# Cross-engine ordering around the B/C projection buffer, the recurrence key inputs and the third layer norm's statistics in the pipelined tower kernel

A Trainium2 kernel in raw Bass, reviewed for correctness before it was run.

## The reference

~~~python
import numpy as np
import jax
import jax.numpy as jnp
def _softmax(x, axis=-1):
    return jax.nn.softmax(x, axis=axis)
def _gelu(x):
    return jax.nn.gelu(x, approximate=True)
def _silu(x):
    return jax.nn.silu(x)
def _sigmoid(x):
    return jax.nn.sigmoid(x)
def _layernorm(x, axis=-1, eps=1e-05):
    m = jnp.mean(x, axis=axis, keepdims=True)
    v = jnp.var(x, axis=axis, keepdims=True)
    return (x - m) / jnp.sqrt(v + eps)
def _scatter_add(tgt, idx, src, axis=0):
    return tgt.at[idx].add(src)
def _segment_sum(src, seg, n):
    return jax.ops.segment_sum(src, seg, n)
kernel_name = 'mk_lm_tower_d1_tok_ids1024_r4_bd6b4f'
def setup_inputs(seed: int=0):
    np.random.seed(seed)
    _w = jnp.asarray
    def _rec_inputs():
        import jax
        import jax.numpy as jnp
        _rk = jax.random.key(seed)
        x = jax.random.randint(jax.random.fold_in(_rk, 1), (64, 128), 0, 50257, jnp.int32)
        return x
    x = _rec_inputs()
    def _L0_tok_setup():
        import jax, jax.numpy as jnp
        import numpy as np
        TIER_BITS = [16, 8, 6, 4]
        def quantize_ste(x, bits):
            if bits >= 16:
                return x
            max_val = float(2 ** (bits - 1) - 1)
            scale = jnp.maximum(jnp.max(jnp.abs(x)), 1e-08) / max_val
            x_q = jnp.clip(jnp.round(x / scale), -max_val, max_val) * scale
            return x + jax.lax.stop_gradient(x_q - x)
        key = jax.random.key(seed)
        ks = jax.random.split(key, 6)
        dim = 256
        sizes = [64, 512 - 64, 4096 - 512, 50257 - 4096]
        tws = [jax.random.normal(ks[i], (sizes[i], dim), dtype=jnp.float32) * 0.02 for i in range(4)]
        input_ids = jax.random.randint(ks[4], (8, 512), 0, 50257, dtype=jnp.int64)
        return {'input_ids': input_ids, 'tw0': tws[0], 'tw1': tws[1], 'tw2': tws[2], 'tw3': tws[3], 'ts0': jnp.ones((1, dim), jnp.float32) * 0.1, 'ts1': jnp.ones((1, dim), jnp.float32) * 0.1, 'ts2': jnp.ones((1, dim), jnp.float32) * 0.1, 'ts3': jnp.ones((1, dim), jnp.float32) * 0.1}
    _L0_tok_all = _L0_tok_setup()
    _L0_tok_in = {k: v for k, v in _L0_tok_all.items() if k in ('tw0', 'tw1', 'tw2', 'tw3', 'ts0', 'ts1', 'ts2', 'ts3')}
    del _L0_tok_all
    def _L0_attn_setup():
        import jax, jax.numpy as jnp
        import numpy as np
        B_, L_, D_ = (2, 1024, 256)
        E_ = 2
        DIN = E_ * D_
        P_ = 64
        H_ = DIN // P_
        N_ = 16
        K_ = 4
        DPROJ = 2 * DIN + 2 * N_ + H_
        CONVD = DIN + 2 * N_
        def rms(x, w, eps=1e-06):
            return x * jax.lax.rsqrt(jnp.mean(x * x, -1, keepdims=True) + eps) * w
        def mixer(x, in_proj_w, conv_w, conv_b, A_param, dt_bias, D_skip, out_proj_w, out_proj_b):
            b, l, _ = x.shape
            proj = x @ in_proj_w.T
            zgate, u, Bc, Cc, dt = jnp.split(proj, [DIN, 2 * DIN, 2 * DIN + N_, 2 * DIN + 2 * N_], axis=-1)
            xBC = jnp.concatenate([u, Bc, Cc], -1)
            xt = jnp.pad(xBC.transpose(0, 2, 1), ((0, 0), (0, 0), (K_ - 1, 0)))
            conv = jax.lax.conv_general_dilated(xt, conv_w, (1,), 'VALID', feature_group_count=CONVD, dimension_numbers=('NCH', 'OIH', 'NCH'))
            xBC = jax.nn.silu(conv.transpose(0, 2, 1) + conv_b)
            u, Bc, Cc = jnp.split(xBC, [DIN, DIN + N_], axis=-1)
            Bc = Bc * jax.lax.rsqrt(jnp.sum(Bc * Bc, -1, keepdims=True) + 1e-06)
            Cc = Cc * jax.lax.rsqrt(jnp.sum(Cc * Cc, -1, keepdims=True) + 1e-06)
            dt = jax.nn.softplus(dt + dt_bias)
            A = jax.nn.relu(A_param)[None, :, None, :]
            uh = u.reshape(b, l, H_, P_)
            def step(carry, inp):
                z, y = carry
                dt_t, B_t, C_t, u_t = inp
                d = dt_t[:, :, None, None]
                Bu = u_t[..., None] * B_t[:, None, None, :]
                z = (z + d * (Bu - A * y)) / (1.0 + d * d * A)
                y = y + d * z
                out = jnp.einsum('bhpn,bn->bhp', y, C_t)
                return ((z, y), out)
            z0 = jnp.zeros((b, H_, P_, N_), x.dtype)
            seq = (dt.transpose(1, 0, 2), Bc.transpose(1, 0, 2), Cc.transpose(1, 0, 2), uh.transpose(1, 0, 2, 3))
            _, ys = jax.lax.scan(step, (z0, jnp.zeros_like(z0)), seq)
            yout = ys.transpose(1, 0, 2, 3) + D_skip[None, None, :, None] * uh
            yout = yout.reshape(b, l, DIN) * jax.nn.silu(zgate)
            return yout @ out_proj_w.T + out_proj_b
        def block_forward(x, norm1_w, in_proj_w, conv_w, conv_b, A_param, dt_bias, D_skip, out_proj_w, out_proj_b, norm2_w, fc1_w, fc1_b, fc2_w, fc2_b):
            x = x + mixer(rms(x, norm1_w), in_proj_w, conv_w, conv_b, A_param, dt_bias, D_skip, out_proj_w, out_proj_b)
            h = rms(x, norm2_w)
            h = jax.nn.gelu(h @ fc1_w.T + fc1_b, approximate=True)
            return x + h @ fc2_w.T + fc2_b
        key = jax.random.key(seed)
        ks = jax.random.split(key, 16)
        s = lambda i, shape, sc=1.0: jax.random.normal(ks[i], shape, jnp.float32) * sc
        return dict(x=s(0, (B_, L_, D_)), norm1_w=jnp.ones((D_,), jnp.float32), in_proj_w=s(1, (DPROJ, D_), D_ ** (-0.5)), conv_w=s(2, (CONVD, 1, K_), 0.3), conv_b=jnp.zeros((CONVD,), jnp.float32), A_param=jax.random.uniform(ks[3], (H_, N_), jnp.float32), dt_bias=s(4, (H_,), 0.2) - 3.0, D_skip=s(5, (H_,), 0.1) + 1.0, out_proj_w=s(6, (D_, DIN), DIN ** (-0.5)), out_proj_b=jnp.zeros((D_,), jnp.float32), norm2_w=jnp.ones((D_,), jnp.float32), fc1_w=s(7, (4 * D_, D_), D_ ** (-0.5)), fc1_b=jnp.zeros((4 * D_,), jnp.float32), fc2_w=s(8, (D_, 4 * D_), (4 * D_) ** (-0.5)), fc2_b=jnp.zeros((D_,), jnp.float32))
    _L0_attn_all = _L0_attn_setup()
    _L0_attn_in = {k: v for k, v in _L0_attn_all.items() if k in ('norm1_w', 'in_proj_w', 'conv_w', 'conv_b', 'A_param', 'dt_bias', 'D_skip', 'out_proj_w', 'out_proj_b', 'norm2_w', 'fc1_w', 'fc1_b', 'fc2_w', 'fc2_b')}
    del _L0_attn_all
    def _L0_ffn_setup():
        import jax, jax.numpy as jnp
        import numpy as np
        EPS = 1e-05
        key = jax.random.key(seed)
        kx, kw, kb = jax.random.split(key, 3)
        B, S, K, N = (8, 2048, 256, 256)
        x = jax.random.normal(kx, (B, S, K), dtype=jnp.float32)
        W = jax.random.normal(kw, (N, K), dtype=jnp.float32) * 0.02
        weight_scale = jnp.maximum(jnp.max(jnp.abs(W), axis=1, keepdims=True) / 127.0, EPS)
        weight_int8 = jnp.clip(jnp.round(W / weight_scale), -128, 127).astype(jnp.int8)
        bias = jax.random.normal(kb, (N,), dtype=jnp.float32) * 0.01
        return {'x': x, 'weight_int8': weight_int8, 'weight_scale': weight_scale, 'bias': bias}
    _L0_ffn_all = _L0_ffn_setup()
    _L0_ffn_in = {k: v for k, v in _L0_ffn_all.items() if k in ('weight_int8', 'weight_scale', 'bias')}
    del _L0_ffn_all
    return {'x': x, 'L0_tok_tw0': _L0_tok_in['tw0'], 'L0_tok_tw1': _L0_tok_in['tw1'], 'L0_tok_tw2': _L0_tok_in['tw2'], 'L0_tok_tw3': _L0_tok_in['tw3'], 'L0_tok_ts0': _L0_tok_in['ts0'], 'L0_tok_ts1': _L0_tok_in['ts1'], 'L0_tok_ts2': _L0_tok_in['ts2'], 'L0_tok_ts3': _L0_tok_in['ts3'], 'L0_attn_norm1_w': _L0_attn_in['norm1_w'], 'L0_attn_in_proj_w': _L0_attn_in['in_proj_w'], 'L0_attn_conv_w': _L0_attn_in['conv_w'], 'L0_attn_conv_b': _L0_attn_in['conv_b'], 'L0_attn_A_param': _L0_attn_in['A_param'], 'L0_attn_dt_bias': _L0_attn_in['dt_bias'], 'L0_attn_D_skip': _L0_attn_in['D_skip'], 'L0_attn_out_proj_w': _L0_attn_in['out_proj_w'], 'L0_attn_out_proj_b': _L0_attn_in['out_proj_b'], 'L0_attn_norm2_w': _L0_attn_in['norm2_w'], 'L0_attn_fc1_w': _L0_attn_in['fc1_w'], 'L0_attn_fc1_b': _L0_attn_in['fc1_b'], 'L0_attn_fc2_w': _L0_attn_in['fc2_w'], 'L0_attn_fc2_b': _L0_attn_in['fc2_b'], 'L0_ffn_weight_int8': _L0_ffn_in['weight_int8'], 'L0_ffn_weight_scale': _L0_ffn_in['weight_scale'], 'L0_ffn_bias': _L0_ffn_in['bias']}
def reference(x, L0_tok_tw0, L0_tok_tw1, L0_tok_tw2, L0_tok_tw3, L0_tok_ts0, L0_tok_ts1, L0_tok_ts2, L0_tok_ts3, L0_attn_norm1_w, L0_attn_in_proj_w, L0_attn_conv_w, L0_attn_conv_b, L0_attn_A_param, L0_attn_dt_bias, L0_attn_D_skip, L0_attn_out_proj_w, L0_attn_out_proj_b, L0_attn_norm2_w, L0_attn_fc1_w, L0_attn_fc1_b, L0_attn_fc2_w, L0_attn_fc2_b, L0_ffn_weight_int8, L0_ffn_weight_scale, L0_ffn_bias):
    import jax
    import jax.numpy as jnp
    def _L0_tok_ref(input_ids, tw0, tw1, tw2, tw3, ts0, ts1, ts2, ts3):
        import jax, jax.numpy as jnp
        import numpy as np
        TIER_BITS = [16, 8, 6, 4]
        def quantize_ste(x, bits):
            if bits >= 16:
                return x
            max_val = float(2 ** (bits - 1) - 1)
            scale = jnp.maximum(jnp.max(jnp.abs(x)), 1e-08) / max_val
            x_q = jnp.clip(jnp.round(x / scale), -max_val, max_val) * scale
            return x + jax.lax.stop_gradient(x_q - x)
        tws = [tw0, tw1, tw2, tw3]
        tss = [ts0, ts1, ts2, ts3]
        table = jnp.concatenate([quantize_ste(tws[i] * tss[i], TIER_BITS[i]) for i in range(4)], axis=0)
        return jnp.take(table, input_ids, axis=0)
    def _L0_attn_ref(x, norm1_w, in_proj_w, conv_w, conv_b, A_param, dt_bias, D_skip, out_proj_w, out_proj_b, norm2_w, fc1_w, fc1_b, fc2_w, fc2_b):
        import jax, jax.numpy as jnp
        import numpy as np
        B_, L_, D_ = (2, 1024, 256)
        E_ = 2
        DIN = E_ * D_
        P_ = 64
        H_ = DIN // P_
        N_ = 16
        K_ = 4
        DPROJ = 2 * DIN + 2 * N_ + H_
        CONVD = DIN + 2 * N_
        def rms(x, w, eps=1e-06):
            return x * jax.lax.rsqrt(jnp.mean(x * x, -1, keepdims=True) + eps) * w
        def mixer(x, in_proj_w, conv_w, conv_b, A_param, dt_bias, D_skip, out_proj_w, out_proj_b):
            b, l, _ = x.shape
            proj = x @ in_proj_w.T
            zgate, u, Bc, Cc, dt = jnp.split(proj, [DIN, 2 * DIN, 2 * DIN + N_, 2 * DIN + 2 * N_], axis=-1)
            xBC = jnp.concatenate([u, Bc, Cc], -1)
            xt = jnp.pad(xBC.transpose(0, 2, 1), ((0, 0), (0, 0), (K_ - 1, 0)))
            conv = jax.lax.conv_general_dilated(xt, conv_w, (1,), 'VALID', feature_group_count=CONVD, dimension_numbers=('NCH', 'OIH', 'NCH'))
            xBC = jax.nn.silu(conv.transpose(0, 2, 1) + conv_b)
            u, Bc, Cc = jnp.split(xBC, [DIN, DIN + N_], axis=-1)
            Bc = Bc * jax.lax.rsqrt(jnp.sum(Bc * Bc, -1, keepdims=True) + 1e-06)
            Cc = Cc * jax.lax.rsqrt(jnp.sum(Cc * Cc, -1, keepdims=True) + 1e-06)
            dt = jax.nn.softplus(dt + dt_bias)
            A = jax.nn.relu(A_param)[None, :, None, :]
            uh = u.reshape(b, l, H_, P_)
            def step(carry, inp):
                z, y = carry
                dt_t, B_t, C_t, u_t = inp
                d = dt_t[:, :, None, None]
                Bu = u_t[..., None] * B_t[:, None, None, :]
                z = (z + d * (Bu - A * y)) / (1.0 + d * d * A)
                y = y + d * z
                out = jnp.einsum('bhpn,bn->bhp', y, C_t)
                return ((z, y), out)
            z0 = jnp.zeros((b, H_, P_, N_), x.dtype)
            seq = (dt.transpose(1, 0, 2), Bc.transpose(1, 0, 2), Cc.transpose(1, 0, 2), uh.transpose(1, 0, 2, 3))
            _, ys = jax.lax.scan(step, (z0, jnp.zeros_like(z0)), seq)
            yout = ys.transpose(1, 0, 2, 3) + D_skip[None, None, :, None] * uh
            yout = yout.reshape(b, l, DIN) * jax.nn.silu(zgate)
            return yout @ out_proj_w.T + out_proj_b
        def block_forward(x, norm1_w, in_proj_w, conv_w, conv_b, A_param, dt_bias, D_skip, out_proj_w, out_proj_b, norm2_w, fc1_w, fc1_b, fc2_w, fc2_b):
            x = x + mixer(rms(x, norm1_w), in_proj_w, conv_w, conv_b, A_param, dt_bias, D_skip, out_proj_w, out_proj_b)
            h = rms(x, norm2_w)
            h = jax.nn.gelu(h @ fc1_w.T + fc1_b, approximate=True)
            return x + h @ fc2_w.T + fc2_b
        return block_forward(x, norm1_w, in_proj_w, conv_w, conv_b, A_param, dt_bias, D_skip, out_proj_w, out_proj_b, norm2_w, fc1_w, fc1_b, fc2_w, fc2_b)
    def _L0_ffn_ref(x, weight_int8, weight_scale, bias):
        import jax, jax.numpy as jnp
        import numpy as np
        EPS = 1e-05
        B, S, K = x.shape
        x2 = x.reshape(-1, K)
        x_scale = jnp.maximum(jnp.abs(x2).max() / 127.0, EPS)
        x_int8 = jnp.clip(jnp.round(x2 / x_scale), -128, 127).astype(jnp.int8)
        acc_i32 = jax.lax.dot_general(x_int8, weight_int8.T, dimension_numbers=(((1,), (0,)), ((), ())), preferred_element_type=jnp.int32)
        out = acc_i32.astype(jnp.float32) * x_scale * weight_scale.T
        out = out + bias
        return out.reshape(B, S, -1)
    h = _L0_tok_ref(x, L0_tok_tw0, L0_tok_tw1, L0_tok_tw2, L0_tok_tw3, L0_tok_ts0, L0_tok_ts1, L0_tok_ts2, L0_tok_ts3)
    h = h + _L0_attn_ref(_layernorm(h, axis=-1), L0_attn_norm1_w, L0_attn_in_proj_w, L0_attn_conv_w, L0_attn_conv_b, L0_attn_A_param, L0_attn_dt_bias, L0_attn_D_skip, L0_attn_out_proj_w, L0_attn_out_proj_b, L0_attn_norm2_w, L0_attn_fc1_w, L0_attn_fc1_b, L0_attn_fc2_w, L0_attn_fc2_b)
    h = h + _L0_ffn_ref(_layernorm(h, axis=-1), L0_ffn_weight_int8, L0_ffn_weight_scale, L0_ffn_bias)
    return h
_drawn_inputs = setup_inputs
def setup_inputs(seed=0):
    import zlib
    import numpy as np
    out = dict(_drawn_inputs(seed))
    spreads = {'L0_tok_ts0': (0.10000000149011612, 0.6),
     'L0_tok_ts1': (0.10000000149011612, 0.6),
     'L0_tok_ts2': (0.10000000149011612, 0.2),
     'L0_tok_ts3': (0.10000000149011612, 0.2),
     'L0_attn_norm1_w': (1.0, 0.2),
     'L0_attn_conv_b': (0.0, 0.1),
     'L0_attn_out_proj_b': (0.0, 0.1),
     'L0_attn_norm2_w': (1.0, 0.2),
     'L0_attn_fc1_b': (0.0, 0.1),
     'L0_attn_fc2_b': (0.0, 0.1)}
    factors = {'L0_ffn_bias': 5.59}
    for name, (base, spread) in spreads.items():
        noise = np.random.default_rng([zlib.crc32(name.encode()), seed]).standard_normal(out[name].shape)
        drawn = base * np.exp(spread * noise) if base else spread * noise
        out[name] = jnp.asarray(drawn.astype(out[name].dtype))
    for name, factor in factors.items():
        out[name] = (out[name] * factor).astype(out[name].dtype)
    return out
~~~

## The kernel before

This version failed with a data race:

~~~text
RaceCondition: Single-core race (core 0)
WRITE(bc) without proper synchronization with prior op READ(bc) which is DVE instruction #197, but this WRITE is only synchronized with DVE instructions through #193.
Prior Instruction I-4090 : DVE TensorTensor wait:S[nrm_dve]>=3 out=[dt.float32@bcd_set:[[128, 128], [1, 128]]] in=[dt.float32@bc_set:[[128, 128], [1, 128]], dt.float32@nrm_set:[[128, 128], [1, 128]]] op=AluOpType.mult  update:S[bc_ready]++1
Current Instruction I-3090 : ACT Activation wait:S[small_mm]>=2 out=[dt.float32@bc_set:[[128, 128], [1, 128]]] in=[dt.float32@bank0_set:[[512, 128], [1, 128]], dt.float32@cols_set+16:[[58, 128], [1, 1]], dt.float32@cols_set+15:[[58, 128], [1, 1]], 0] func=ActivationFunctionType.Identity  update:S[tap0]++1
~~~

Parts that the change does not touch are left out, as marked.

~~~python
from contextlib import ExitStack
import concourse.bass as bass
from concourse import mybir
from concourse.alu_op_type import AluOpType as ALU
ACT = mybir.ActivationFunctionType
AX = mybir.AxisListType
F32 = mybir.dt.float32
BF16 = mybir.dt.bfloat16
I32 = mybir.dt.int32
I8 = mybir.dt.int8
P = 128
SEQS, LEN, D = 64, 128, 256
KD = D // P
G = 4
GROUPS = SEQS // G
TOK = G * LEN
DIN, NST, HEADS, HP = 512, 16, 8, 64
UT = DIN // P
FF = 4 * D
FT = FF // P
SMALL = 2 * NST
TAPS = 4
HG = 2
CH = 2
CL = LEN // CH
SC = G * CH
LANES = HG * SC
RMS_STEP = 46
TIERS = [0, 64, 512, 4096, 50257]
LEVELS = [0.0, 127.0, 31.0, 7.0]
# ... lines 31 to 33 left out
STREAM = 12
FOLD = 6
TILES3 = ROWS3 // STREAM
RING = 6
GATHERS = 8
MAGIC = 12582912.0
RSQRT_SEED = 1597463007.0
DOWN40, DOWN80 = 2.0 ** -40, 2.0 ** -80
COLUMNS = (("a_eff", HG), ("omega", HG), ("neg_omega", HG), ("inv_a", HG), ("norm1", KD), ("norm2", KD),
           ("bc_tap", TAPS), ("bc_bias", 1), ("dt_bias", 1), ("u_tap", UT * TAPS), ("u_bias", UT), ("d_skip", UT),
           ("fc1_bias", FT), ("part0", 1), ("part1", 1), ("neg_part0", 1), ("eps6", 1), ("inv_levels", 4))
WIDTH = sum(n for _, n in COLUMNS)
# ... lines 46 to 50 left out
def build(nc, a, out):
    with ExitStack() as ctx:
        def sb(name, shape, dt=F32):
            return ctx.enter_context(nc.sbuf_tensor(name, shape, dt))
        def sem(name):
            return ctx.enter_context(nc.semaphore(name))
# ... lines 57 to 87 left out
        bank = [ctx.enter_context(nc.psum_tensor(f"bank{i}", [P, 512], F32)) for i in range(8)]
# ... lines 89 to 106 left out
        LATE_WEIGHTS = ((w_fc1, "w_fc1"), (w_out, "w_out"), (w_fc2, "w_fc2"), (out_b, "out_b"), (fc2_b, "fc2_b"))
        def rows(g, j=0, n=1):
            return h[:, bass.ds((g * G + j) * D, n * D)]
        with ExitStack() as part:
            def tmp(name, shape, dt=F32):
                return part.enter_context(nc.sbuf_tensor(name, shape, dt))
# ... lines 113 to 126 left out
            LATE = LATE_WEIGHTS
# ... lines 128 to 139 left out
            WEIGHTS = ((w_in, "w_in"), (w8, "w_q"), (norm_sum, "norm_sum"), (causal, "causal"))
            QUADS = SEQS // 4
            PAIRS = SEQS // 2
            SETS = 3
            HOT_FROM = 8
# ... lines 145 to 315 left out
        LEAD = 3
        stage = ctx.enter_context(ExitStack())
        def sb(name, shape, dt=F32):
            return stage.enter_context(nc.sbuf_tensor(name, shape, dt))
# ... lines 320 to 345 left out
        MT = [sb(f"MT{i}", [P, G, LEN]) for i in range(4)]
# ... lines 347 to 360 left out
        bc_rows = nc.dram_tensor("bc_rows", (G, SMALL, LEN), F32, kind="Internal").ap()
        d_rows = nc.dram_tensor("d_rows", (G, SMALL, LEN), F32, kind="Internal").ap()
# ... lines 363 to 379 left out
        d_ready = signal("d_ready", 1)
        bc_ready = signal("bc_ready", 1)
        d_stored = signal("d_stored", 16)
        bc_stored = signal("bc_stored", 16)
# ... lines 384 to 386 left out
        x_ready = signal("x_ready", 4)
        bk_ready = signal("bk_ready", HG)
        rec = signal("rec", 2 * CL)
        sq_ready = signal("sq_ready", 1)
# ... lines 391 to 422 left out
        mu3_ready = signal("mu3_ready", 1)
        ln3 = signal("ln3", 4)
        x3 = signal("x3", G)
        mx = signal("mx", 2)
# ... lines 427 to 451 left out
            pool.wait_ge(ln.sem, ln.at(g, 1))
            pool.tensor_tensor(lnst[:, 1, :], lnst[:, 0, :], half[:, 0:G], ALU.pow).then_inc(ln.sem, 1)
            pool.wait_ge(ln.sem, ln.at(g, 2))
            pool.tensor_tensor(lnst[:, 2, :], lnst[:, 1, :], lnst[:, 1, :], ALU.mult).then_inc(ln.sem, 1)
            pool.wait_ge(ln.sem, ln.at(g, 3))
            pool.tensor_tensor(lnst[:, 3, :], lnst[:, 2, :], var, ALU.mult).then_inc(ln.sem, 1)
            pool.wait_ge(ln.sem, ln.at(g, 4))
            pool.tensor_tensor(lnst[:, 3, :], lnst[:, 3, :], eps6[:], ALU.add).then_inc(ln.sem, 1)
            pool.wait_ge(ln.sem, ln.at(g, 5))
            pool.tensor_tensor(lnst[:, 4, :], lnst[:, 3, :], half[:, 0:G], ALU.pow).then_inc(ln.sem, 1)
            pool.wait_ge(ln.sem, ln.at(g, 6))
            pool.tensor_tensor(lnst[:, 6, :], lnst[:, 1, :], lnst[:, 4, :], ALU.mult).then_inc(ln.sem, 1)
            pool.wait_ge(ln.sem, ln.at(g, 7))
            pool.tensor_tensor(lnst[:, 7, :], lnst[:, 6, :], minus[:], ALU.mult).then_inc(ln.sem, 1)
            pool.wait_ge(ln.sem, ln.at(g, 8))
            pool.tensor_tensor(lnst[:, 7, :], lnst[:, 7, :], mv[:, :, 0], ALU.mult).then_inc(ln.sem, 1)
            pool.tensor_copy(rs1[:, bass.ds(g * G, G)], lnst[:, 1, :]).then_inc(ln.sem, 1)
            pool.tensor_tensor(off1[:, bass.ds(g * G, G)], mv[:, :, 0], lnst[:, 1, :], ALU.mult).then_inc(ln.sem, 1)
        def act_norm_rows(act, g):
            if since(g):
                act.wait_ge(xr_T.sem, xr_T.at(g - 1))
            if since(g, 3):
                act.wait_ge(xm_T.sem, xm_T.at(g - 3))
            act.wait_ge(ln.sem, ln.at(g))
            for j in range(G):
                act.activation(xr[:, j, :], rows(g, j), ACT.Identity, bias=lnst[:, 7, j:j + 1],
                               scale=lnst[:, 6, j:j + 1]).then_inc(xr_ready.sem, 1)
        def pe_transpose_rows(pe, g):
            pe.wait_ge(xr_ready.sem, xr_ready.at(g))
            if since(g, 2):
                pe.wait_ge(utok_ready.sem, utok_ready.at(g - 2))
            elif since(g):
                pe.wait_ge(nrm_act.sem, nrm_act.at(0, 1))
                pe.wait_ge(d_ready.sem, d_ready.at(0))
            for k in range(KD):
                for j in range(G):
                    last = pe.transpose(tb[k][:, j * LEN:(j + 1) * LEN], xr[:, j, k * P:(k + 1) * P], ident[:])
                last.then_inc(xr_T.sem, 1)
        def act_rows_T(act, g):
            if since(g):
                act.wait_ge(z_mm.sem, z_mm.at(g - 1))
            for k in range(KD):
                act.wait_ge(xr_T.sem, xr_T.at(g, k + 1))
                act.activation(xT[:, k, :], tb[k][:, :], ACT.Copy).then_inc(xT_ready.sem, 1)
        def project(pe, dst, c0, c1, done):
            for k in range(KD):
                last = pe.matmul(dst, w_in[:, k, c0:c1], xT[:, k, :], start=(k == 0), stop=(k == KD - 1))
            last.then_inc(done, 1)
        def pe_small(pe, g):
            pe.wait_ge(xT_ready.sem, xT_ready.at(g))
            for part in range(2):
                c0 = 2 * DIN + part * SMALL
                for k in range(KD):
                    for j in range(G):
                        last = pe.matmul(tb[part][SMALL * j:SMALL * (j + 1), 0:LEN],
                                         w_in[:, k, c0:c0 + SMALL], xT[:, k, j * LEN:(j + 1) * LEN],
                                         start=(k == 0), stop=(k == KD - 1), skip_group_check=True)
            last.then_inc(small_mm.sem, 1)
        def act_small_in(act, g):
            bc_in, dt_raw = tb[0][:, 0:LEN], tb[1][:, 0:LEN]
            act.wait_ge(small_mm.sem, small_mm.at(g))
            act.activation(bc[:], bc_in, ACT.Identity, bias=c("bc_bias"), scale=c("bc_tap", TAPS - 1)) \
                .then_inc(tap0.sem, 1)
            act.activation(dt[:], dt_raw, ACT.Identity, bias=c("dt_bias")).then_inc(dt_in.sem, 1)
            act.activation(soft[:], dt_raw, ACT.Abs, bias=c("dt_bias")).then_inc(dt_in.sem, 1)
        def act_small_dt(act, g):
            act.wait_ge(dt_in.sem, dt_in.at(g))
            act.activation(soft[:], soft[:], ACT.Exp, scale=-1.0).then_inc(dt_act.sem, 1)
            act.wait_ge(dt_act.sem, dt_act.at(g, 1))
            act.activation(soft[:], soft[:], ACT.Ln, bias=1.0).then_inc(dt_act.sem, 1)
        def act_small_silu(act, g):
            act.wait_ge(cv.sem, cv.at(g))
            act.activation(bc[:], bc[:], ACT.Silu).then_inc(bc_silu.sem, 1)
            act.wait_ge(bc_silu.sem, bc_silu.at(g))
            act.activation(bsq[:], bc[:], ACT.Square).then_inc(bc_sq.sem, 1)
        def act_small_norm(act, g):
            act.wait_ge(ss_mm.sem, ss_mm.at(g))
            act.activation(bsq[:], tb[1][:, LEN:2 * LEN], ACT.Identity, bias=c("eps6")).then_inc(nrm_act.sem, 1)
        def act_small_rsqrt(act, g):
            act.preload_act_table_set("natural_log_exp_and_others")
            act.wait_ge(nrm_act.sem, nrm_act.at(g, 1))
            act.activation(nrm[:], bsq[:], ACT.Ln).then_inc(nrm_act.sem, 1)
            act.wait_ge(nrm_act.sem, nrm_act.at(g, 2))
            act.activation(nrm[:], nrm[:], ACT.Exp, scale=-0.5).then_inc(nrm_act.sem, 1)
        def dve_conv_small(dve, g):
            dve.wait_ge(tap0.sem, tap0.at(g))
            for i in range(1, TAPS):
                if i > 1:
                    dve.wait_ge(cv.sem, cv.at(g, i - 1))
                dve.scalar_tensor_tensor(bc[:, i:], tb[0][:, 0:LEN - i], c("bc_tap", TAPS - 1 - i), bc[:, i:],
                                         ALU.mult, ALU.add).then_inc(cv.sem, 1)
        def pe_ss(pe, g):
            pe.wait_ge(bc_sq.sem, bc_sq.at(g))
            pe.matmul(tb[1][:, LEN:2 * LEN], norm_sum[:], bsq[:], start=True, stop=True).then_inc(ss_mm.sem, 1)
        def dve_d(dve, g):
            if since(g):
                dve.wait_ge(d_stored.sem, d_stored.at(g - 1))
            dve.wait_ge(dt_act.sem, dt_act.at(g))
            dve.scalar_tensor_tensor(dd[:], dt[:], 0.0, soft[:], ALU.max, ALU.add) \
                .then_inc(d_ready.sem, 1)
        def dve_bc(dve, g):
            if since(g):
                dve.wait_ge(bc_stored.sem, bc_stored.at(g - 1))
            dve.wait_ge(nrm_act.sem, nrm_act.at(g))
            dve.scalar_tensor_tensor(bcd[:], nrm[:], -0.5, nrm[:], ALU.mult, ALU.mult).then_inc(nrm_dve.sem, 1)
            dve.wait_ge(nrm_dve.sem, nrm_dve.at(g, 1))
            dve.tensor_tensor(bcd[:], bsq[:], bcd[:], ALU.mult).then_inc(nrm_dve.sem, 1)
            dve.wait_ge(nrm_dve.sem, nrm_dve.at(g, 2))
            dve.scalar_tensor_tensor(nrm[:], bcd[:], 1.5, nrm[:], ALU.add, ALU.mult).then_inc(nrm_dve.sem, 1)
            dve.wait_ge(nrm_dve.sem, nrm_dve.at(g, 3))
            dve.tensor_tensor(bcd[:], bc[:], nrm[:], ALU.mult).then_inc(bc_ready.sem, 1)
        def sp_replicate(sp, g):
            sp.wait_ge(d_ready.sem, d_ready.at(g))
            if since(g):
                sp.wait_ge(d_in.sem, d_in.at(g - 1))
                sp.wait_ge(x_ready.sem, x_ready.at(g - 1))
            sp.dma_start(d_rows.rearrange("j r t -> (j r) t"), dd[:]).then_inc(d_stored.sem, 16)
            sp.wait_ge(d_stored.sem, d_stored.at(g))
            for hg in range(HG):
                for head in range(4):
                    row = 4 * hg + head
                    sp.dma_start(d_rep[32 * head:32 * head + 32, hg, :].rearrange("p (j t) -> p j t", j=G),
                                 d_rows[:, row:row + 1, :].rearrange("j r t -> r j t").to_broadcast([32, G, LEN])) \
                        .then_inc(d_in.sem, 16)
            sp.wait_ge(bc_ready.sem, bc_ready.at(g))
            if since(g):
                sp.wait_ge(b_in.sem, b_in.at(g - 1))
                sp.wait_ge(c_in.sem, c_in.at(g - 1))
            sp.dma_start(bc_rows.rearrange("j r t -> (j r) t"), bcd[:]).then_inc(bc_stored.sem, 16)
            sp.wait_ge(bc_stored.sem, bc_stored.at(g))
            if since(g):
                sp.wait_ge(bk_ready.sem, bk_ready.at(g - 1))
                sp.wait_ge(kq.sem, kq.at(g - 1))
            for rep, row, arrived in ((b_rep, 0, b_in), (c_rep, NST, c_in)):
                for k in range(P // NST):
                    sp.dma_start(rep[k * NST:(k + 1) * NST, :].rearrange("p (j t) -> p j t", j=G),
                                 bc_rows[:, row:row + NST, :].rearrange("j r t -> r j t")).then_inc(arrived.sem, 16)
        def act_rep(act, g, hgs):
            if hgs[0] == 0:
                if since(g):
                    act.wait_ge(rec.sem, rec.at(g - 1))
                    act.wait_ge(bk_ready.sem, bk_ready.at(g - 1))
                act.wait_ge(d_in.sem, d_in.at(g))
            for hg in hgs:
                for part, w in ((0, "omega"), (1, "neg_omega")):
                    act.activation(X2[:, :, part, hg * SC:(hg + 1) * SC], chunks(d_rep[:, hg, :]), ACT.Copy,
                                   scale=c(w, hg)).then_inc(x_ready.sem, 1)
        def dve_bk(dve, g, hg):
            if hg == 0:
                if since(g):
                    dve.wait_ge(k_ready.sem, k_ready.at(g - 1))
                dve.wait_ge(x_ready.sem, x_ready.at(g))
                dve.wait_ge(b_in.sem, b_in.at(g))
            s = slice(hg * SC, (hg + 1) * SC)
            dve.scalar_tensor_tensor(bk[:, :, s], X2[:, :, 0, s], c("inv_a", hg), chunks(b_rep[:]),
                                     ALU.mult, ALU.mult).then_inc(bk_ready.sem, 1)
        def pool_recurrence(pool, g, steps):
            if steps[0] == 0:
                if since(g):
                    pool.wait_ge(kq.sem, kq.at(g - 1))
                    pool.wait_ge(k_ready.sem, k_ready.at(g - 1))
                pool.wait_ge(x_ready.sem, x_ready.at(g))
            for t in steps:
                if t:
                    pool.wait_ge(rec.sem, rec.at(g, 2 * t))
                pool.tensor_tensor(stp[:], Gs[:, t, ::-1, :], X2[:, t, :, :], ALU.mult).then_inc(rec.sem, 1)
                pool.wait_ge(rec.sem, rec.at(g, 2 * t + 1))
                pool.tensor_tensor(Gs[:, t + 1, :, :], Gs[:, t, :, :], stp[:], ALU.add).then_inc(rec.sem, 1)
        def act_squares(act, g):
            act.wait_ge(rec.sem, rec.at(g))
            if since(g):
                act.wait_ge(y_mm.sem, y_mm.at(g - 1))
            act.activation(sq.rearrange("p (t a l) -> p t a l", t=CL, a=2), Gs[:, 1:, :, :], ACT.Square, scale=DOWN40) \
                .then_inc(sq_ready.sem, 1)
        def first(ap):
            return ap.rearrange("p t (s c) -> p c s t", c=CH)[:, 0]
        def second(ap):
            return ap.rearrange("p t (s c) -> p c s t", c=CH)[:, 1]
        def dve_keys(dve, g):
            dve.wait_ge(sq_ready.sem, sq_ready.at(g))
            sq4 = sq.rearrange("p (t a l) -> p t a l", t=CL, a=2)
            dve.tensor_tensor(rm[:], sq4[:, :, 0, :], sq4[:, :, 1, :], ALU.add).then_inc(kq.sem, 1)
            if since(g):
                dve.wait_ge(s_mm.sem, s_mm.at(g - 1))
            dve.tensor_tensor(Kf[:, :, 0:CL], first(bk[:]), first(Gs[:, 0:CL, 1, :]), ALU.mult).then_inc(k_ready.sem, 1)
            dve.tensor_tensor(Kf[:, :, 2 * CL:3 * CL], second(bk[:]), second(Gs[:, 0:CL, 1, :]), ALU.mult) \
                .then_inc(k_ready.sem, 1)
            lane0 = lambda ap: ap.rearrange("p (s c) -> p c s", c=CH)[:, 0]
            dve.wait_ge(kq.sem, kq.at(g, 1))
            dve.reciprocal(rm_end[:], lane0(rm[:, CL - 1, :])).then_inc(kq.sem, 1)
            dve.wait_ge(kq.sem, kq.at(g, 2))
            dve.scalar_tensor_tensor(ends[:, 0, :], lane0(Gs[:, CL, 1, :]), DOWN80, rm_end[:],
                                     ALU.mult, ALU.mult).then_inc(kq.sem, 1)
            dve.scalar_tensor_tensor(ends[:, 1, :], lane0(Gs[:, CL, 0, :]), DOWN80, rm_end[:],
                                     ALU.mult, ALU.mult).then_inc(kq.sem, 1)
            dve.wait_ge(c_in.sem, c_in.at(g))
            if since(g):
                dve.wait_ge(s_mm.sem, s_mm.at(g - 1))
            for hg in range(HG):
                dve.tensor_tensor(Qf[:, hg, :].rearrange("p (s t) -> p s t", t=CL),
                                  Gs[:, 1:, 0, hg * SC:(hg + 1) * SC].rearrange("p t s -> p s t"),
                                  c_rep[:].rearrange("p (s t) -> p s t", t=CL), ALU.mult).then_inc(kq.sem, 1)
            dve.wait_ge(kq.sem, kq.at(g, 4))
            dve.tensor_scalar(ends[:, 2, :], ends[:, 1, :], c("part0"), None, ALU.mult)
            dve.tensor_scalar(ends[:, 3, :], ends[:, 1, :], c("part1"), None, ALU.mult).then_inc(kq.sem, 1)
            dve.wait_ge(kq.sem, kq.at(g, 7))
            dve.scalar_tensor_tensor(ends[:, 2, :], ends[:, 0, :], c("part1"), ends[:, 2, :], ALU.mult, ALU.add)
            dve.scalar_tensor_tensor(ends[:, 3, :], ends[:, 0, :], c("neg_part0"), ends[:, 3, :],
                                     ALU.mult, ALU.add).then_inc(kq.sem, 1)
            dve.wait_ge(kq.sem, kq.at(g, 8))
            t1 = sq[:, 0:2 * SC * CL].rearrange("p (a s t) -> p a s t", a=2, s=SC)
            bcast = lambda i: ends[:, i, :].unsqueeze(2).to_broadcast([P, SC, CL])
            dve.tensor_tensor(t1[:, 0], first(Gs[:, 0:CL, 1, :]), bcast(2), ALU.mult).then_inc(kq.sem, 1)
            dve.tensor_tensor(t1[:, 1], first(Gs[:, 0:CL, 0, :]), bcast(3), ALU.mult).then_inc(kq.sem, 1)
            dve.wait_ge(kq.sem, kq.at(g, 10))
            dve.tensor_tensor(t1[:, 0], t1[:, 0], t1[:, 1], ALU.add).then_inc(kq.sem, 1)
            dve.wait_ge(kq.sem, kq.at(g, 11))
            dve.tensor_tensor(Kf[:, :, CL:2 * CL], first(bk[:]), t1[:, 0], ALU.mult).then_inc(k_ready.sem, 1)
        def dve_inverse(dve, g):
            dve.reciprocal(rm[:], rm[:]).then_inc(inverted.sem, 1)
        def dve_queries(dve, g):
            dve.wait_ge(inverted.sem, inverted.at(g))
            for hg in range(HG):
                q = Qf[:, hg, :].rearrange("p (s t) -> p s t", t=CL)
                dve.scalar_tensor_tensor(q, rm[:, :, hg * SC:(hg + 1) * SC].rearrange("p t s -> p s t"), DOWN80, q,
                                         ALU.mult, ALU.mult).then_inc(q_ready.sem, 1)
        def pe_u(pe, g, tiles):
            for f in tiles:
                if since(g):
                    pe.wait_ge(gate1.sem, gate1.at(g - 1, f + 1))
                project(pe, pj[f][:, :], DIN + f * P, DIN + (f + 1) * P, u_mm.sem)
        def act_u_tap0(act, g):
            for f in range(UT):
                act.wait_ge(u_mm.sem, u_mm.at(g, f + 1))
                if since(g):
                    act.wait_ge(yg_ready.sem, yg_ready.at(g - 1, f + 1))
                act.activation(uT[:, f, :], pj[f][:, :], ACT.Identity, bias=c("u_bias", f),
                               scale=c("u_tap", f * TAPS + TAPS - 1)).then_inc(u_tap0.sem, 1)
        def dve_conv_u(dve, g, tiles):
            n = tiles[0] * (TAPS - 1)
            for i in range(1, TAPS):
                for f in tiles:
                    ps = pj[f][:, :].rearrange("p (s t) -> p s t", s=G)
                    acc = uT[:, f, :].rearrange("p (s t) -> p s t", s=G)
                    if i == 1:
# ... lines 697 to 827 left out
            for j in range(G):
                act.activation(xr[:, j, :], xl[:, j, :], ACT.Copy, scale=ssq[:, 2, j:j + 1]).then_inc(xm_ready.sem, 1)
        def pe_mlp_T(pe, g):
            pe.wait_ge(xm_ready.sem, xm_ready.at(g))
            for k in range(KD):
                for j in range(G):
                    last = pe.transpose(sbk[k][:, j * LEN:(j + 1) * LEN], xr[:, j, k * P:(k + 1) * P], ident[:])
                last.then_inc(xm_T.sem, 1)
        def act_mlp_T(act, g):
            for k in range(KD):
                act.wait_ge(xm_T.sem, xm_T.at(g, k + 1))
                act.activation(mT[:, k, :], sbk[k][:, :], ACT.Copy).then_inc(xmT_ready.sem, 1)
        def pe_fc1(pe, g, n, scanned):
            if n == 0:
                pe.wait_ge(xmT_ready.sem, xmT_ready.at(g))
            if n < 4:
                if scanned is not None:
                    pe.wait_ge(z_ready.sem, z_ready.at(scanned, n + 1))
            else:
                pe.wait_ge(gelu.sem, gelu.at(g, n - 3))
            for k in range(KD):
                last = pe.matmul(pj[n % 4][:, :], w_fc1[:, k, n * P:(n + 1) * P], mT[:, k, :],
                                 start=(k == 0), stop=(k == KD - 1))
            last.then_inc(f1_mm.sem, 1)
        def act_gelu(act, g, n):
            act.wait_ge(f1_mm.sem, f1_mm.at(g, n + 1))
            if n >= LEAD:
                act.wait_ge(f2_mm.sem, f2_mm.at(g, n - LEAD + 1))
            elif since(g):
                act.wait_ge(f2_mm.sem, f2_mm.at(g - 1))
            act.activation(gl[n % LEAD][:], pj[n % 4][:, :], ACT.Gelu_apprx_tanh, bias=c("fc1_bias", n)) \
                .then_inc(gelu.sem, 1)
        def pe_fc2(pe, g, n):
            if n == 0:
                pe.wait_ge(x2_ready.sem, x2_ready.at(g))
            pe.wait_ge(gelu.sem, gelu.at(g, n + 1))
            for j in range(G):
                last = pe.matmul(sbk[j // 2][:, (j % 2) * D:(j % 2 + 1) * D], gl[n % LEAD][:, j * LEN:(j + 1) * LEN],
                                 w_fc2[:, n, :], start=(n == 0 and j % 2 == 0), stop=(n == FT - 1),
                                 skip_group_check=True)
                if n == FT - 1 and j == 1:
                    last.then_inc(f2_mm.sem, 1)
            last.then_inc(f2_mm.sem, 1)
        def pool_residual(pool, g):
            pool.wait_ge(x2_ready.sem, x2_ready.at(g))
            pool.tensor_tensor(rows(g, 0, G), rows(g, 0, G), xl[:].rearrange("p j c -> p (j c)"), ALU.add) \
                .then_inc(hx.sem, 1)
            pool.drain()
            pool.tensor_tensor(rows(g, 0, G).rearrange("p (j c) -> p j c", j=G),
                               rows(g, 0, G).rearrange("p (j c) -> p j c", j=G),
                               fc2_b[:].unsqueeze(1).to_broadcast([P, G, D]), ALU.add).then_inc(hx.sem, 1)
        def dve_h2(dve, g):
            dve.wait_ge(hx.sem, hx.at(g))
            for n in range(2):
                dve.wait_ge(f2_mm.sem, f2_mm.at(g, FT + n))
                dve.tensor_tensor(rows(g, 2 * n, 2), sbk[n][:, :], rows(g, 2 * n, 2), ALU.add) \
                    .then_inc(h2_ready.sem, 1)
        def dve_stats3(dve, g, j):
            if j == 0:
                dve.drain()
                if since(g):
                    dve.wait_ge(ln3.sem, ln3.at(g - 1))
            dve.bn_stats(st3[:, j, :], rows(g, j)).then_inc(stats3.sem, 1)
        def dve_mean3(dve, g):
            dve.drain()
            for j in range(G):
                dve.bn_aggr(mv3[:, j, :], st3[:, j, :]).then_inc(bn3.sem, 1)
            dve.wait_ge(bn3.sem, bn3.at(g))
            dve.tensor_copy(mu3[:, bass.ds(g * G, G)], mv3[:, :, 0]).then_inc(mu3_ready.sem, 1)
        def pool_rstd3(pool, g):
            pool.wait_ge(bn3.sem, bn3.at(g))
            if since(g):
                pool.wait_ge(x3.sem, x3.at(g - 1))
            pool.tensor_tensor(lnst[:, 5, :], mv3[:, :, 1], eps5[:], ALU.add).then_inc(ln3.sem, 1)
            pool.wait_ge(ln3.sem, ln3.at(g, 1))
            pool.tensor_tensor(lnst[:, 5, :], lnst[:, 5, :], half[:, 0:G], ALU.pow).then_inc(ln3.sem, 1)
            pool.wait_ge(ln3.sem, ln3.at(g, 2))
            pool.tensor_tensor(back3[:], lnst[:, 5, :], minus[:], ALU.mult).then_inc(ln3.sem, 1)
            pool.tensor_copy(rs3[:, bass.ds(g * G, G)], lnst[:, 5, :])
            pool.wait_ge(ln3.sem, ln3.at(g, 3))
            pool.tensor_tensor(back3[:], back3[:], mv3[:, :, 0], ALU.mult).then_inc(ln3.sem, 1)
        tmp3 = rm[:].rearrange("p t l -> p (t l)").rearrange("p (j c) -> p j c", j=G)
        def act_x3(act, g, staged):
            act.wait_ge(q_ready.sem, q_ready.at(staged))
            if since(g):
                act.wait_ge(mx.sem, mx.at(g - 1, 1))
            act.wait_ge(ln3.sem, ln3.at(g))
            for j in range(G):
                act.activation(tmp3[:, j, :], rows(g, j), ACT.Identity, bias=back3[:, j:j + 1],
                               scale=rs3[:, bass.ds(g * G + j, 1)]).then_inc(x3.sem, 1)
        def dve_max3(dve, g):
            dve.wait_ge(x3.sem, x3.at(g))
            dve.tensor_reduce(mx3[:], tmp3, AX.X, ALU.max, apply_absolute_value=True).then_inc(mx.sem, 1)
            dve.wait_ge(mx.sem, mx.at(g, 1))
            dve.tensor_tensor(gmax[:], gmax[:], mx3[:], ALU.max).then_inc(mx.sem, 1)
        def turns(eng, turn):
            turn(0, True, False, False, False, True)
            turn(1, True, True, False, False, True)
            turn(2, True, True, True, False, True)
            turn(3, True, True, True, True, True)
            with eng.Fori(4, GROUPS - 1) as g:
                turn(g, True, True, True, True, True)
            turn(GROUPS - 1, True, True, True, True, False)
            turn(GROUPS, False, True, True, True, False)
            turn(GROUPS + 1, False, False, True, True, False)
            turn(GROUPS + 2, False, False, False, True, False)
        def pe_turn(pe):
            def turn(g, first, second, third, fourth, nxt):
                p, m = g - 1, g - 2
                for f in range(UT):
                    if first and f == 2:
                        pe_transpose_rows(pe, g)
                    if second:
                        pe_z(pe, p, f)
                if third:
                    pe_mlp_T(pe, m)
                if first:
                    pe_small(pe, g)
                for n in range(FT + LEAD):
                    if third and n < FT:
                        pe_fc1(pe, m, n, p if second else None)
                    if second and n == FT:
# ... lines 950 to 974 left out
        def act_turn(act):
            def turn(g, first, second, third, fourth, nxt):
                p, m = g - 1, g - 2
                if second:
# ... lines 979 to 1008 left out
                if first:
                    act_small_rsqrt(act, g)
                if fourth:
                    act_x3(act, g - 3, p if second else GROUPS - 1)
                if first:
                    act_u_tap0(act, g)
                if nxt:
                    act_norm_rows(act, g + 1)
                if first:
                    act_silu_u(act, g, (0, 1))
                    act_silu_u(act, g, (2,))
                if second:
                    act_sum_squares(act, p, 0)
                if first:
                    act_silu_u(act, g, (3,))
                if second:
                    act_sum_squares(act, p, 1)
            act_norm_rows(act, 0)
            turns(act, turn)
        def dve_turn(dve):
            def turn(g, first, second, third, fourth, nxt):
                p, m = g - 1, g - 2
                if nxt:
                    dve_quantise(dve, g + 1)
                if first:
                    dve_conv_small(dve, g)
                if second:
                    for hg in range(HG):
                        dve_bk(dve, p, hg)
                if first:
                    dve_d(dve, g)
                if second:
                    dve_keys(dve, p)
                    dve_inverse(dve, p)
                    dve_queries(dve, p)
                if nxt:
                    dve_row_stats(dve, g + 1)
                if second:
                    dve_layer_norm(dve, p)
                    for hh in range(4):
                        dve_mask(dve, p, 0, hh)
                if third:
                    dve_h2(dve, m)
                if second:
                    dve_skip(dve, p, (0, 1))
                    for hh in range(4):
                        dve_mask(dve, p, 1, hh)
                    dve_gate(dve, p, (0, 1))
                    dve_skip(dve, p, (2, 3))
                    dve_gate(dve, p, (2, 3))
                if first:
                    dve_conv_u(dve, g, (0, 1))
                    dve_conv_u(dve, g, (2,))
                if second:
                    dve_x2(dve, p, 0)
                if first:
                    dve_conv_u(dve, g, (3,))
                if second:
                    dve_x2(dve, p, 1)
                if first:
                    dve_bc(dve, g)
                if third:
                    for j in range(G):
                        dve_stats3(dve, m, j)
                    dve_mean3(dve, m)
                if fourth:
                    dve_max3(dve, g - 3)
            dve_quantise(dve, 0)
            dve_row_stats(dve, 0)
            turns(dve, turn)
        def pool_turn(pool):
            def turn(g, first, second, third, fourth, nxt):
                p, m = g - 1, g - 2
                if third:
                    pool_residual(pool, m)
                if first:
                    pool_recurrence(pool, g, range(0, CL // 2))
                if nxt:
                    pool_norm_factors(pool, g + 1)
                if first and third:
                    pool_recurrence(pool, g, range(CL // 2, RMS_STEP))
                    pool_rms(pool, p)
                    pool_recurrence(pool, g, range(RMS_STEP, CL))
                elif first:
                    pool_recurrence(pool, g, range(CL // 2, CL))
                if second and not (first and third):
                    pool_rms(pool, p)
                if third:
                    pool_rstd3(pool, m)
            pool_norm_factors(pool, 0)
            turns(pool, turn)
        with nc.Block() as block:
            @block.sync
            def _(sp):
                def turn(g, first, second, third, fourth, nxt):
                    if first:
                        sp_replicate(sp, g)
                turns(sp, turn)
            @block.tensor
            def _(pe):
                pe.wait_ge(w_late, 16 * len(LATE_WEIGHTS))
                pe.wait_ge(w_scaled, KD)
                pe_turn(pe)
            @block.scalar
            def _(act):
                act.wait_ge(w_late, 16 * len(LATE_WEIGHTS))
                for k in range(KD):
                    act.activation(w_fc1[:, k, :], w_fc1[:, k, :], ACT.Copy, scale=c("norm2", k)).then_inc(w_scaled, 1)
                act_turn(act)
            @block.vector
            def _(dve):
                dve.tensor_copy(Gs[:, 0, 0, :], c("part0").to_broadcast([P, LANES]))
                dve.tensor_copy(Gs[:, 0, 1, :], c("part1").to_broadcast([P, LANES]))
                dve.memset(eps5[:], 1e-5)
                dve.memset(eps6[:], 1e-6)
                dve.memset(minus[:], -1.0)
                dve.memset(half[:], -0.5).then_inc(begun, 1)
                dve_turn(dve)
            @block.gpsimd
            def _(pool):
                pool.wait_ge(begun, 1)
                pool.wait_ge(w_late, 16 * len(LATE_WEIGHTS))
                pool_turn(pool)
        stage.close()
        with ExitStack() as part:
            def tmp(name, shape, dt=F32):
                return part.enter_context(nc.sbuf_tensor(name, shape, dt))
# ... lines 1136 to 1144 left out
            DROWS = G - 1
# ... lines 1146 to 1334 left out
def kernel(x, L0_tok_tw0, L0_tok_tw1, L0_tok_tw2, L0_tok_tw3, L0_tok_ts0, L0_tok_ts1, L0_tok_ts2, L0_tok_ts3,
# ... lines 1336 to 1353 left out
    A = f["L0_attn_A_param"]
# ... lines 1355 to 1360 left out
    cols["bc_tap"][:] = np.tile(taps[DIN:], (G, 1))
    cols["bc_bias"][:, 0] = np.tile(f["L0_attn_conv_b"][DIN:], G)
# ... lines 1363 to 1395 left out
    a = {k: nc.dram_tensor(f"in_{k}", v.shape, mybir.dt.from_np(v.dtype), kind="ExternalInput").ap()
         for k, v in arrays.items()}
    out = nc.dram_tensor("out", (SEQS, LEN, D), F32, kind="ExternalOutput").ap()
# ... lines 1399 to 1402 left out
~~~

## The change

The revision closes the reported race on `bc`: the scalar engine now waits for the previous group's normalised B/C product before it refills the small-projection buffers. The vector engine now waits for its own `bk` writes before it forms the keys. The absolute-max step of group g-3 moves ahead of the statistics of group g-2, so its wait on `x3` also protects `mv3` and the separate wait on `ln3` can go.

~~~diff
--- before.py
+++ after.py
@@ -508,8 +508,10 @@
                                          start=(k == 0), stop=(k == KD - 1), skip_group_check=True)
             last.then_inc(small_mm.sem, 1)
         def act_small_in(act, g):
             bc_in, dt_raw = tb[0][:, 0:LEN], tb[1][:, 0:LEN]
+            if since(g):
+                act.wait_ge(bc_ready.sem, bc_ready.at(g - 1))
             act.wait_ge(small_mm.sem, small_mm.at(g))
             act.activation(bc[:], bc_in, ACT.Identity, bias=c("bc_bias"), scale=c("bc_tap", TAPS - 1)) \
                 .then_inc(tap0.sem, 1)
             act.activation(dt[:], dt_raw, ACT.Identity, bias=c("dt_bias")).then_inc(dt_in.sem, 1)
@@ -632,8 +634,9 @@
             sq4 = sq.rearrange("p (t a l) -> p t a l", t=CL, a=2)
             dve.tensor_tensor(rm[:], sq4[:, :, 0, :], sq4[:, :, 1, :], ALU.add).then_inc(kq.sem, 1)
             if since(g):
                 dve.wait_ge(s_mm.sem, s_mm.at(g - 1))
+            dve.wait_ge(bk_ready.sem, bk_ready.at(g))
             dve.tensor_tensor(Kf[:, :, 0:CL], first(bk[:]), first(Gs[:, 0:CL, 1, :]), ALU.mult).then_inc(k_ready.sem, 1)
             dve.tensor_tensor(Kf[:, :, 2 * CL:3 * CL], second(bk[:]), second(Gs[:, 0:CL, 1, :]), ALU.mult) \
                 .then_inc(k_ready.sem, 1)
             lane0 = lambda ap: ap.rearrange("p (s c) -> p c s", c=CH)[:, 0]
@@ -884,10 +887,8 @@
                     .then_inc(h2_ready.sem, 1)
         def dve_stats3(dve, g, j):
             if j == 0:
                 dve.drain()
-                if since(g):
-                    dve.wait_ge(ln3.sem, ln3.at(g - 1))
             dve.bn_stats(st3[:, j, :], rows(g, j)).then_inc(stats3.sem, 1)
         def dve_mean3(dve, g):
             dve.drain()
             for j in range(G):
@@ -1066,14 +1067,14 @@
                 if second:
                     dve_x2(dve, p, 1)
                 if first:
                     dve_bc(dve, g)
+                if fourth:
+                    dve_max3(dve, g - 3)
                 if third:
                     for j in range(G):
                         dve_stats3(dve, m, j)
                     dve_mean3(dve, m)
-                if fourth:
-                    dve_max3(dve, g - 3)
             dve_quantise(dve, 0)
             dve_row_stats(dve, 0)
             turns(dve, turn)
         def pool_turn(pool):
~~~

## The check

The check is the build for the chip, then a run in the instruction-level simulator with its race detector on. The run must end, and the outputs must be finite and agree with the reference within bounds. The ways it can end:

A. it passes
B. a data race: two accesses to the same memory (SBUF, PSUM or DRAM) that nothing orders, a PSUM bank conflict among them
C. a semaphore race: a wait that different increments can meet, or an increment or clear that is not ordered with a wait and can change what the wait sees
D. deadlock or hang: instructions wait on each other for ever, whether the build finds the cycle, the simulator stops, or the run times out
E. NaN or inf turns up in an output or on the way
F. wrong values: finite, but they differ from the reference by more than the check allows
G. a read of memory that was never written or still holds another tile's data, or an access out of bounds
H. the build refuses the kernel: no space, an operand or instruction that the hardware rules do not allow, or a check of the builder such as low-precision accumulation
I. the chip stops the program with an error

## The review, before the run

**`bc`, `dt`, `soft`, `bsq`, `nrm`.** ACT refills all of these for group g. Their last DVE readers for group g-1 stand at or before the final multiply of `dve_bc`, `dve.tensor_tensor(bcd[:], bc[:], nrm[:], ALU.mult).then_inc(bc_ready.sem, 1)`. The new `act.wait_ge(bc_ready.sem, bc_ready.at(g - 1))` waits for g increments. `dve_d(g-1)` reads `dt` and `soft` earlier in DVE order, so the same wait covers it. PE's read of `bsq` is closed by `ss_mm`. The reported pair, and the pairs that would have followed it, are ordered.

**Can the new ACT wait deadlock?** ACT ends turn g-1 with `act_sum_squares(act, p, 1)`, or with the last `act_silu_u` in turn 0. By then DVE should be past nearly everything in its turn g-1 before `dve_bc`. `dve_bc(g-1)` needs `nrm_act` from ACT turn g-1 and `bc_stored.at(g-2)`. SP can deliver that store after `bc_ready(g-2)`, `x_ready(g-3)` and its own earlier DMAs. Nothing there needs ACT turn g.

**`bk`.** `dve_bk(p, 0..1)` makes two increments before `dve_keys(p)`, which now waits `bk_ready.at(g)`. This is a same-engine read after write, which the Trainium skill's VectorE page says is not made safe by the pipeline drain. The wait's producers precede it in the same stream, so it cannot hang.

**`mv3` without the `ln3` wait.** Pool reads `mv3` in the first and last steps of `pool_rstd3`, and the last step is the fourth `ln3` increment. ACT waits `ln3.at(g)`, four per group, before `act_x3`. DVE waits `x3.at(g-3)` in `dve_max3`, now ahead of `dve_stats3(m)`. Since m-1 = g-3, the chain Pool to ACT to DVE covers the reuse. It exists whenever m is at least 1: "third" holds in turns 2 to GROUPS+1 and "fourth" in turns 3 to GROUPS+2, and turn 2 has m = 0 with no earlier reader. Loop turns 4 to GROUPS-2 set both flags.

**The moved `dve_max3`.** `act_x3(g-3)` needs `q_ready(p)` from earlier in DVE turn g, `mx` from turn g-1, and `ln3(g-3)` from Pool turn g-1. Pool there needs `bn3(g-3)` from DVE turn g-1 and `x3(g-4)` from ACT turn g-1. There is no cycle, and the two tail turns resolve the same way.

**`tmp3` over `rm`.** It holds 64 × 16 = 1024 elements, equal to 4 × 256. ACT writes after `q_ready` and the previous reduce. DVE rewrites `rm` only in the next turn's keys, after waiting `x3`.

**Counts.** `kq` reaches 1, 2, 4, 7, 8, 10, 11, matching its waits. `f2_mm` makes nine per group, with banks released at 8 and 9. `nrm_act` makes three and `ln3` four.

**Replication.** `dd`, `bcd`, `d_rows`, `bc_rows`, `d_rep`, `b_rep` and `c_rep` each wait for their previous consumer: `d_stored`, `bc_stored`, `d_in`, `b_in` with `c_in`, `x_ready`, `bk_ready`, `kq`. DMA waits use full group counts.

**PSUM.** DVE's read of `tb[0]` follows `tap0`. `pe_ss` writes `tb[1]` after `bc_sq`, which follows ACT's reads of that bank. For g of at least 2, `pe_transpose_rows` leans on `utok_ready.at(g-2)`, whose producer is not shown.

**Statistics.** `dve.drain()` remains before `bn_stats` reads the rows from `dve_h2`, and again before `bn_aggr`. No arithmetic, shape or dtype changes, and no semaphore or buffer is added.

**Least trust.** The earlier run stopped at group 1's small projection, so the later pipeline stages may never have run under the detector. The unshown handoffs of `xl`, `pj`, `sbk` and `tb` in turns 1 to 4 could hide another unordered pair. Every shown buffer closes.

Chances: A 64%, B 20%, C 2%, D 4%, E 1%, F 5%, G 1%, H 2%, I 1%.

Forecast: A

## The result

The version passed the check. It also gave the right result on a Trainium2 chip.

## Why

The earlier run decides the first place. The detector there named the ACT write of `bc` carrying `wait:S[small_mm]>=2` against the DVE read that carries `wait:S[nrm_dve]>=3`. With one `small_mm` increment per group and three `nrm_dve` increments before that multiply, these are group 1's refill and group 0's last read. ACT was ordered only with DVE instructions through #193, and the read was #197.

That read is `dve.tensor_tensor(bcd[:], bc[:], nrm[:], ALU.mult).then_inc(bc_ready.sem, 1)`. The new line, `act.wait_ge(bc_ready.sem, bc_ready.at(g - 1))`, stands ahead of the activation that writes `bc`. `bc_ready` rises once per group, so group 1 waits for 1. The wait sits on exactly the read that was reported.

The same wait covers `dt` and `soft`. In the DVE turn, `dve_d(dve, g)` comes well before `dve_bc(dve, g)`, so the increment also follows the reads in `dve_d`. It covers `nrm` and `bsq` too, because their last DVE readers are in `dve_bc`.

A slip to `bc_ready.at(g)` would have hung. In ACT order that wait would come before group g's `nrm_act` increments. In DVE order, `dve_bc(g)` waits for `nrm_act` before it raises `bc_ready`. Each would wait for the other (not run).

`bk` is written by two `dve_bk` calls, each adding one to `bk_ready`, and `dve_keys` now waits `bk_ready.at(g)` before it reads. Both writers stand earlier in the same stream, so the wait cannot hang. Whether the check would have refused the old form is not settled. The earlier report was a different pair, and no run leaves out this wait alone.

`mv3` lost its direct wait on `ln3`. Two chains still order DVE's next write after Pool's last read.

The first goes through ACT. `dve_max3(dve, g - 3)` waits for `x3`, ACT raises `x3` only after `act.wait_ge(ln3.sem, ln3.at(g))`, and the fourth `ln3` increment is the multiply by `mv3[:, :, 0]`. The change puts `dve_max3` ahead of `dve_mean3(dve, m)`, so this chain precedes the next write of `mv3` in DVE order.

The second chain was there already. Pool runs `pool_rstd3` for group g-3 at the end of its turn g-1, then `pool_residual` for group g-2 at the start of turn g, which raises `hx`. DVE waits `dve.wait_ge(hx.sem, hx.at(g))` in `dve_h2(dve, m)`, before the statistics. By reading, dropping the `ln3` wait would have stayed ordered even without moving `dve_max3` (not run).

Moving `dve_max3` earlier creates no cycle. `act_x3` for group g-3 needs `q_ready` from earlier in the same DVE turn (from turn GROUPS in the last two turns), `mx` from the previous turn, and `ln3` for g-3. Pool can produce that `ln3` from DVE and ACT work of turn g-1. None of these depends on the statistics that now follow.

The alias `tmp3` over `rm` holds as well. ACT fills it after `q_ready`, and in the code shown DVE next rewrites `rm` in the next turn's `dve_keys`, after the reduce that reads it.

The pass shows that the detector found no unordered pair in this run and that the outputs agreed with the reference within the check's bounds. It does not show which of the three edits beyond the `bc` wait was necessary. The handoffs inside the omitted lines rest on the result alone.

## On a chip

A simulator pass does not by itself prove silicon timing: the Trainium skill's VectorE page on DVE perf modes reports same-engine reads on trn2 that come back stale with no semaphore between the two operations. Here a run on a Trainium2 chip also gave the right result, though nothing shown says how many runs or what timing spread it covered.

## The review in hindsight

The forecast was right. The deciding step was "The reported pair, and the pairs that would have followed it, are ordered", which placed the last DVE reader of every refilled buffer at or before the `bc_ready` increment instead of checking `bc` alone.

There are two gaps, neither of which changed the letter. On `mv3` the review gave only the chain Pool to ACT to DVE. It missed the shorter one: `pool_residual` follows the earlier `pool_rstd3` in Pool order, and `dve_h2` waits for `hx` before the statistics. By reading, that chain keeps the reuse of `mv3` ordered without the move (not run).

On `bk` the review was right to want a wait, but it left out that the same page reports one intervening DVE operation removing the measured staleness. The `rm` addition in `dve_keys` stands between the `bk` writes and the first `Kf` product, so the measured back-to-back case is not exactly this one. That is an observation about the cases measured; the semaphore wait is what orders the pair.

## What to carry to other kernels

When a race report names one buffer, list every buffer that the writing helper refills, find each one's last reader on every other engine, and check that a wait follows each of them; here one wait on `bc_ready` covered the vector engine's reads of `bc`, `dt`, `soft`, `bsq` and `nrm`, while `ss_mm` covered the tensor engine's read of `bsq`. When a wait is removed, look for every remaining chain in program order plus semaphores from the last reader to the next writer, over the first, steady and last turns. When a consumer moves earlier, check that none of its producers depends on the work that now follows it.
